# Order of the Vector engine's per-slot work in both GRU layers, and the mixture planner's reserved half-slots

A Trainium2 kernel in raw Bass, reviewed for correctness before it was run.

## The reference

~~~python
import numpy as np
import jax
import jax.numpy as jnp
def _softmax(x, axis=-1):
    return jax.nn.softmax(x, axis=axis)
def _gelu(x):
    return jax.nn.gelu(x, approximate=True)
def _silu(x):
    return jax.nn.silu(x)
def _sigmoid(x):
    return jax.nn.sigmoid(x)
def _layernorm(x, axis=-1, eps=1e-05):
    m = jnp.mean(x, axis=axis, keepdims=True)
    v = jnp.var(x, axis=axis, keepdims=True)
    return (x - m) / jnp.sqrt(v + eps)
def _scatter_add(tgt, idx, src, axis=0):
    return tgt.at[idx].add(src)
def _segment_sum(src, seg, n):
    return jax.ops.segment_sum(src, seg, n)
kernel_name = 'mk_cond_resid_d2_seqx_r4_e79b26'
def setup_inputs(seed: int=0):
    np.random.seed(seed)
    _w = jnp.asarray
    def _rec_inputs():
        import jax
        import jax.numpy as jnp
        _rk = jax.random.key(seed)
        x = -0.0003929 + 0.9999 * jax.random.normal(jax.random.fold_in(_rk, 1), (2, 1024, 256), jnp.float32)
        _lenS = 1024 - jax.random.randint(jax.random.fold_in(_rk, 7), (2,), 0, max(1, 1024 // 4) + 1, jnp.int32)
        _lenS2 = 1024 - jax.random.randint(jax.random.fold_in(_rk, 8), (2,), 0, max(1, 1024 // 4) + 1, jnp.int32)
        cond_1024 = 0.00513981 + 1.0024 * jax.random.normal(jax.random.fold_in(_rk, 11), (2, 256), jnp.float32)
        return (x, cond_1024)
    x, cond_1024 = _rec_inputs()
    def _L0_cond_setup():
        import jax, jax.numpy as jnp
        import numpy as np
        EMBED = 256
        HID = 256
        B, T = (32, 128)
        def _gru_layer(x, Wih, Whh, bih, bhh):
            H = Whh.shape[1]
            xg = jnp.einsum('bti,gi->tbg', x, Wih) + bih
            def step(h, xt):
                hg = h @ Whh.T + bhh
                xr, xz, xn = jnp.split(xt, 3, axis=-1)
                hr, hz, hn = jnp.split(hg, 3, axis=-1)
                r = jax.nn.sigmoid(xr + hr)
                z = jax.nn.sigmoid(xz + hz)
                n = jnp.tanh(xn + r * hn)
                h_new = (1.0 - z) * n + z * h
                return (h_new, h_new)
            h0 = jnp.zeros((x.shape[0], H), dtype=x.dtype)
            _, ys = jax.lax.scan(step, h0, xg)
            return jnp.transpose(ys, (1, 0, 2))
        key = jax.random.key(seed)
        ks = jax.random.split(key, 16)
        s_in = 1.0 / np.sqrt(EMBED)
        s_h = 1.0 / np.sqrt(HID)
        return {'x': jax.random.normal(ks[0], (B, T, EMBED), jnp.float32), 'context': jax.random.normal(ks[1], (B, HID), jnp.float32), 'W_in': jax.random.uniform(ks[2], (HID, EMBED), jnp.float32, -s_in, s_in), 'b_in': jax.random.uniform(ks[3], (HID,), jnp.float32, -s_in, s_in), 'Wih0': jax.random.uniform(ks[4], (3 * HID, HID), jnp.float32, -s_h, s_h), 'Whh0': jax.random.uniform(ks[5], (3 * HID, HID), jnp.float32, -s_h, s_h), 'bih0': jax.random.uniform(ks[6], (3 * HID,), jnp.float32, -s_h, s_h), 'bhh0': jax.random.uniform(ks[7], (3 * HID,), jnp.float32, -s_h, s_h), 'Wih1': jax.random.uniform(ks[8], (3 * HID, HID), jnp.float32, -s_h, s_h), 'Whh1': jax.random.uniform(ks[9], (3 * HID, HID), jnp.float32, -s_h, s_h), 'bih1': jax.random.uniform(ks[10], (3 * HID,), jnp.float32, -s_h, s_h), 'bhh1': jax.random.uniform(ks[11], (3 * HID,), jnp.float32, -s_h, s_h), 'W_out': jax.random.uniform(ks[12], (EMBED, HID), jnp.float32, -s_h, s_h), 'b_out': jax.random.uniform(ks[13], (EMBED,), jnp.float32, -s_h, s_h), 'W_gate': jax.random.uniform(ks[14], (HID, HID), jnp.float32, -s_h, s_h), 'b_gate': jax.random.uniform(ks[15], (HID,), jnp.float32, -s_h, s_h)}
    _L0_cond_all = _L0_cond_setup()
    _L0_cond_in = {k: v for k, v in _L0_cond_all.items() if k in ('W_in', 'b_in', 'Wih0', 'Whh0', 'bih0', 'bhh0', 'Wih1', 'Whh1', 'bih1', 'bhh1', 'W_out', 'b_out', 'W_gate', 'b_gate')}
    del _L0_cond_all
    def _L1_cond_setup():
        import jax, jax.numpy as jnp
        import numpy as np
        D, HS, HE, E, K = (256, 512, 256, 8, 2)
        B, T = (4, 256)
        N_SHARED = 1
        key = jax.random.key(seed)
        ks = jax.random.split(key, 9)
        g = lambda k, shape, s: jax.random.normal(k, shape, jnp.float32) * s
        return {'x': g(ks[0], (B, T, D), 1.0), 't_emb': g(ks[1], (B, D), 1.0), 'router_W': g(ks[2], (2 * D, E), 0.01), 'router_bias': jnp.zeros((E,), jnp.float32), 'w1': g(ks[3], (D, HS), 0.02), 'w3': g(ks[4], (D, HS), 0.02), 'w2': g(ks[5], (HS, D), 0.02), 'W1e': g(ks[6], (E, D, HE), 0.02), 'W2e': g(ks[7], (E, HE, D), 0.02)}
    _L1_cond_all = _L1_cond_setup()
    _L1_cond_in = {k: v for k, v in _L1_cond_all.items() if k in ('router_W', 'router_bias', 'w1', 'w3', 'w2', 'W1e', 'W2e')}
    del _L1_cond_all
    return {'x': x, 'cond_1024': cond_1024, 'L0_cond_W_in': _L0_cond_in['W_in'], 'L0_cond_b_in': _L0_cond_in['b_in'], 'L0_cond_Wih0': _L0_cond_in['Wih0'], 'L0_cond_Whh0': _L0_cond_in['Whh0'], 'L0_cond_bih0': _L0_cond_in['bih0'], 'L0_cond_bhh0': _L0_cond_in['bhh0'], 'L0_cond_Wih1': _L0_cond_in['Wih1'], 'L0_cond_Whh1': _L0_cond_in['Whh1'], 'L0_cond_bih1': _L0_cond_in['bih1'], 'L0_cond_bhh1': _L0_cond_in['bhh1'], 'L0_cond_W_out': _L0_cond_in['W_out'], 'L0_cond_b_out': _L0_cond_in['b_out'], 'L0_cond_W_gate': _L0_cond_in['W_gate'], 'L0_cond_b_gate': _L0_cond_in['b_gate'], 'L1_cond_router_W': _L1_cond_in['router_W'], 'L1_cond_router_bias': _L1_cond_in['router_bias'], 'L1_cond_w1': _L1_cond_in['w1'], 'L1_cond_w3': _L1_cond_in['w3'], 'L1_cond_w2': _L1_cond_in['w2'], 'L1_cond_W1e': _L1_cond_in['W1e'], 'L1_cond_W2e': _L1_cond_in['W2e']}
def reference(x, cond_1024, L0_cond_W_in, L0_cond_b_in, L0_cond_Wih0, L0_cond_Whh0, L0_cond_bih0, L0_cond_bhh0, L0_cond_Wih1, L0_cond_Whh1, L0_cond_bih1, L0_cond_bhh1, L0_cond_W_out, L0_cond_b_out, L0_cond_W_gate, L0_cond_b_gate, L1_cond_router_W, L1_cond_router_bias, L1_cond_w1, L1_cond_w3, L1_cond_w2, L1_cond_W1e, L1_cond_W2e):
    import jax
    import jax.numpy as jnp
    def _L0_cond_ref(x, context, W_in, b_in, Wih0, Whh0, bih0, bhh0, Wih1, Whh1, bih1, bhh1, W_out, b_out, W_gate, b_gate):
        import jax, jax.numpy as jnp
        import numpy as np
        EMBED = 256
        HID = 256
        B, T = (32, 128)
        def _gru_layer(x, Wih, Whh, bih, bhh):
            H = Whh.shape[1]
            xg = jnp.einsum('bti,gi->tbg', x, Wih) + bih
            def step(h, xt):
                hg = h @ Whh.T + bhh
                xr, xz, xn = jnp.split(xt, 3, axis=-1)
                hr, hz, hn = jnp.split(hg, 3, axis=-1)
                r = jax.nn.sigmoid(xr + hr)
                z = jax.nn.sigmoid(xz + hz)
                n = jnp.tanh(xn + r * hn)
                h_new = (1.0 - z) * n + z * h
                return (h_new, h_new)
            h0 = jnp.zeros((x.shape[0], H), dtype=x.dtype)
            _, ys = jax.lax.scan(step, h0, xg)
            return jnp.transpose(ys, (1, 0, 2))
        ctx = context[:, None, :]
        mixed = jnp.tanh(jnp.einsum('bte,he->bth', x, W_in) + b_in + ctx)
        h1 = _gru_layer(mixed, Wih0, Whh0, bih0, bhh0)
        h2 = _gru_layer(h1, Wih1, Whh1, bih1, bhh1)
        gate = jax.nn.sigmoid(jnp.einsum('bh,gh->bg', context, W_gate) + b_gate)
        gated = gate[:, None, :] * h2 + h2
        return jnp.einsum('bth,eh->bte', gated, W_out) + b_out
    def _L1_cond_ref(x, t_emb, router_W, router_bias, w1, w3, w2, W1e, W2e):
        import jax, jax.numpy as jnp
        import numpy as np
        D, HS, HE, E, K = (256, 512, 256, 8, 2)
        B, T = (4, 256)
        N_SHARED = 1
        Bb, Tt, C = x.shape
        xf = x.reshape(-1, C)
        tf = jnp.broadcast_to(t_emb[:, None, :], (Bb, Tt, C)).reshape(-1, C)
        N = xf.shape[0]
        shared = jax.nn.silu(xf @ w1) * (xf @ w3) @ w2
        s = jax.nn.sigmoid((jnp.concatenate([xf, tf], axis=-1) @ router_W).astype(jnp.float32))
        sel_scores = s + router_bias
        _, topk_idx = jax.lax.top_k(sel_scores, K)
        s_sel = jnp.take_along_axis(s, topk_idx, axis=1)
        denom = s_sel.sum(axis=1, keepdims=True)
        gates = jnp.where(denom > 1e-09, s_sel / (denom + 1e-09), 1.0 / K).astype(x.dtype)
        combine = jnp.zeros((N, E), x.dtype).at[jnp.arange(N)[:, None], topk_idx].add(gates)
        h = jax.nn.gelu(jnp.einsum('nc,ech->enh', xf, W1e), approximate=False)
        y = jnp.einsum('enh,ehc->enc', h, W2e)
        routed = jnp.einsum('ne,enc->nc', combine, y)
        return ((shared + routed) / (N_SHARED + K)).reshape(Bb, Tt, C)
    x = x + _L0_cond_ref(x, cond_1024, L0_cond_W_in, L0_cond_b_in, L0_cond_Wih0, L0_cond_Whh0, L0_cond_bih0, L0_cond_bhh0, L0_cond_Wih1, L0_cond_Whh1, L0_cond_bih1, L0_cond_bhh1, L0_cond_W_out, L0_cond_b_out, L0_cond_W_gate, L0_cond_b_gate)
    x = x + _L1_cond_ref(x, cond_1024, L1_cond_router_W, L1_cond_router_bias, L1_cond_w1, L1_cond_w3, L1_cond_w2, L1_cond_W1e, L1_cond_W2e)
    return x
_drawn_inputs = setup_inputs
def setup_inputs(seed=0):
    import zlib
    import numpy as np
    out = dict(_drawn_inputs(seed))
    spreads = {'L1_cond_router_bias': (0.0, 0.587)}
    factors = {'L0_cond_b_in': 8.0,
     'L0_cond_bih0': 3.219,
     'L0_cond_bhh0': 8.0,
     'L0_cond_bhh1': 3.757,
     'L0_cond_W_gate': 3.904,
     'L0_cond_b_gate': 60.505,
     'L1_cond_router_W': 8.0,
     'L1_cond_w1': 7.059,
     'L1_cond_w3': 6.929,
     'L1_cond_w2': 6.919,
     'L1_cond_W1e': 4.468,
     'L1_cond_W2e': 4.341}
    for name, (base, spread) in spreads.items():
        noise = np.random.default_rng([zlib.crc32(name.encode()), seed]).standard_normal(out[name].shape)
        drawn = base * np.exp(spread * noise) if base else spread * noise
        out[name] = jnp.asarray(drawn.astype(out[name].dtype))
    for name, factor in factors.items():
        out[name] = (out[name] * factor).astype(out[name].dtype)
    return out
~~~

## The kernel before

This version passed the check below.

Parts that the change does not touch are left out, as marked.

~~~python
from contextlib import ExitStack
import concourse.bass as bass
from concourse import mybir
from concourse.alu_op_type import AluOpType as ALU
ACT = mybir.ActivationFunctionType
AX = mybir.AxisListType
F32 = mybir.dt.float32
P = 128
B, T, D = 2, 1024, 256
KT = D // P
NQ = 4
U = D // NQ
UB = U // 32
NGATE = 4
CH = 16
ROWS = CH * B
GROUPS = 6 * [8 * CH] + [7 * CH, 5 * CH, 4 * CH]
LAG = CH + 3
SHORT = 56 * CH
ELT = 4
ROW = 2 + UB * ELT
STEP = B * ROW
HS, E, HE = 512, 8, 256
TB = 512
TG = max(GROUPS) * B
SH = HS // P
UNITS = [("s", i) for i in range(SH)] + [("e", i) for i in range(E)]
def places_biases(t):
    return CH <= t < T - CH
def r_first(l, t):
    s = t + LAG * l
    return s % CH not in ((0, 4, 8, 12) if s >= SHORT else (4, 12))
def projection_pieces(l):
    return {4: 0, 12: 1} if l == 0 else {0: 0, 1: 1}
def mixing_pieces():
    free = [s for s in range(1, GROUPS[0]) if s % CH > 2]
    pieces = [(i, q, kt) for i in range(KT, KT * B * T // TB) for q in range(2) for kt in range(KT)]
    return dict(zip(free, pieces))
class Mixture:
    def __init__(self, first, steps, window):
        self.first, self.end, self.steps, self.window = first, first + steps, steps, window
        self.begin = self.end + LAG + 5
        self.sparse = window >= GROUPS[0]
        self.pieces = range(2 if steps > 5 * CH else 1)
        self.y_done = f"y{KT - 1}{self.pieces[-1]}"
        self.ops = {k: [] for k in ("pe", "act", "dve")}
        self.when, self.value, self.engine, self.signals = {}, {}, {}, {}
    def transfer(self, name, after, took):
        self.when[name], self.engine[name], self.value[name] = self.when[after] + took, "spread", 32
        self.signals[name] = after
    def add(self, engine, name, waits, issue, beside=False, even=False):
        last = self.ops[engine][-1][0] if self.ops[engine] else -1
        gap = lambda w: 2 if engine == "pe" and self.engine[w] != "pe" else 0 if engine != "pe" and self.engine[w] == "pe" else 1
        h = max([self.when[w] + gap(w) for w in waits] + [last + (0 if beside else 1)])
        while self.busy(engine, h) or even and self.sparse and h % 2:
            h += 1
        assert h < 2 * self.window, (name, h)
        done_before = [n for n, e in self.engine.items() if e == engine and self.half(n) == h // self.window]
        self.when[name], self.engine[name], self.value[name] = h, engine, len(done_before) + 1
        self.ops[engine].append((h, name, waits, issue))
    def busy(self, engine, h):
        j, part = (h // 2 + self.begin) % CH, h % 2
        if engine == "pe":
            return j in projection_pieces(part ^ 1) or part == 1 and (self.sparse or self.window > 5 * CH and j % 8 != 6)
        if engine == "act":
            return ((j - LAG) if part else j) % CH == 2 or self.sparse and part == 1
        return (j, part) in ((13, 0), (1, 1), (2, 1))
    def half(self, name):
        return self.when[self.signals.get(name, name)] // self.window
    def total(self, engine, half):
        return sum(1 for n, e in self.engine.items() if e == engine and self.half(n) == half)
    def past_half(self, engine, half):
        mine = [o for o in self.ops[engine] if o[0] // self.window == half]
        late = [k for k, o in enumerate(mine) if any(self.half(w) != half for w in o[2])]
        if late or half == 0:
            k = max(late, default=0)
            return half, k + 1, mine[k][0]
        before = [o for o in self.ops[engine] if o[0] // self.window == half - 1]
        return half - 1, len(before), before[-1][0]
    def past_slot(self, half):
        return max(max(self.past_half(k, half)[2] for k in self.ops), half * self.window) // 2
def gru_moe_kernel(nc, a, out):
    with ExitStack() as ctx:
        def sb(name, *shape):
            return ctx.enter_context(nc.sbuf_tensor(name, list(shape), F32))
        def sem(name):
            return ctx.enter_context(nc.semaphore(name))
        w_in = sb("w_in", P, KT, D)
        w_x = [sb(f"w_x{l}", P, KT, NQ, 3 * U) for l in range(2)]
        w_h = [sb(f"w_h{l}", P, KT, NQ, 3 * U) for l in range(2)]
        biases = [sb(f"biases{l}", P, NGATE * U) for l in range(2)]
        w_out = sb("w_out", P, KT, D)
        w_gate = sb("w_gate", P, KT, D)
        w_r = sb("w_r", P, 2 * KT, E)
        w_1 = sb("w_1", P, KT, HS)
        w_3 = sb("w_3", P, KT, HS)
        w_2 = sb("w_2", P, SH, D)
        w_1e = sb("w_1e", P, E, KT, HE)
        w_2e = sb("w_2e", P, E, KT, D)
        b_in = sb("b_in", P, KT)
        b_out = sb("b_out", P, KT)
        b_gate = sb("b_gate", P, KT)
        b_r = sb("b_r", E, 1)
        cond = sb("cond", P, KT, B)
        ones = sb("ones", P, ROWS)
        x_t = sb("x_t", P, KT, T * B)
        mixed = sb("mixed", P, KT, T * B + ROWS)
        hist = sb("hist", P, KT, ROWS + T * B)
        w_b = [hist[:, 0, l * NQ * NGATE * U:(l + 1) * NQ * NGATE * U].rearrange("p (q u) -> p q u", q=NQ) for l in range(2)]
        in_bias = sb("in_bias", P, KT, B)
        gate_th = sb("gate_th", P, KT, B)
        gate1 = sb("gate1", P, KT, B)
        b_gate_half = sb("b_gate_half", P, KT)
        r_bias = sb("r_bias", E, B)
        stage = [sb(f"stage{l}", P, KT, ROWS) for l in range(2)]
        cells = [sb(f"cells{l}", P, CH * STEP) for l in range(2)]
        factors = [sb(f"factors{l}", P, STEP) for l in range(2)]
        r_pre = [sb(f"r_pre{l}", P, ROWS, UB) for l in range(2)]
        z_pre = [sb(f"z_pre{l}", P, ROWS, UB) for l in range(2)]
        n_second = [[sb(f"n_second{l}_{p}", P, ROWS, UB, 3) for p in range(2)] for l in range(2)]
        x2 = sb("x2", P, KT, TG)
        y = sb("y", P, KT, TG)
        NB = TG // 32
        score_th = sb("score_th", E, TG)
        scores = sb("scores", 32, 2, TG)
        by_tok = sb("by_tok", 32, 2, NB, 32)
        order = sb("order", 32, E)
        top = sb("top", 32, NB)
        rest = sb("rest", 32, NB, E)
        equal = sb("equal", 32, NB, E)
        lead = sb("lead", 32, NB)
        mask = sb("mask", 32, NB, E)
        sel = sb("sel", 32, NB, E)
        denom = sb("denom", 32, NB)
        big = sb("big", 32, NB)
        recip = sb("recip", 32, NB)
        tie = sb("tie", 32, NB)
        comb = sb("comb", 32, NB, 32)
        comb_t = sb("comb_t", P, TG)
        c_all = sb("c_all", P, E, TG)
        act_t = [sb(f"act_t{i}", P, KT, TG) for i in range(2)]
        mid = sb("mid", P, 2, TG)
        hid = [sb(f"hid{i}", P, KT, TG) for i in range(2)]
        weights = nc.dram_tensor("weights", (E, TG), F32, kind="Internal").ap()
        banks = [ctx.enter_context(nc.psum_tensor(f"bank{i}", [P, 512], F32)) for i in range(8)]
        r_sums = [[banks[l][:, p * U:(p + 1) * U] for p in range(2)] for l in range(2)]
        sums = [[banks[2 + l][:, p * NGATE * U:(p + 1) * NGATE * U] for p in range(2)] for l in range(2)]
        acc = banks[4][:, :].rearrange("p (m n) -> p m n", m=KT)
        ups = [banks[5 + i][:, :].rearrange("p (m n) -> p m n", n=TG) for i in range(2)]
        n_scan = [banks[l][:, 2 * U:2 * U + 3 * B * UB] for l in range(2)]
        n_first = [banks[7][:, 3 * ROWS * UB * l:3 * ROWS * UB * (l + 1)].rearrange("p (r b e) -> p r b e", b=UB, e=3) for l in range(2)]
        s_ld = sem("s_ld")
        s_xld = [sem(f"s_xld{i}") for i in range(B * T // TB)]
        s_bld = sem("s_bld")
        s_wld = [sem(f"s_wld{l}") for l in range(2)]
        s_mld = sem("s_mld")
        s_set = sem("s_set")
        s_bias = sem("s_bias")
        s_zero = sem("s_zero")
        s_mps = sem("s_mps")
        s_cps = sem("s_cps")
        s_mix = sem("s_mix")
        s_gate = sem("s_gate")
        s_stg = sem("s_stg")
        s_bps = sem("s_bps")
        s_bsb = sem("s_bsb")
        s_x0 = sem("s_x0")
        s_hist = sem("s_hist")
        KINDS = ("r", "pe", "turn", "for_n", "n", "for_h", "h", "pool", "bias", "x", "xn", "go")
        sets = [[{k: sem(f"s_{k}{l}_{p}") for k in KINDS} for p in range(2)] for l in range(2)]
        m_sets = [{k: sem(f"m_{k}_{p}") for k in ("pe", "dve", "act", "spread", "out", "go")} for p in range(2)]
        def numbers(semaphores):
            nums = [s.num for s in semaphores.values()]
            assert nums == list(range(nums[0], nums[0] + len(nums)))
            return range(nums[0], nums[0] + len(nums))
        first_loads = [(w_in, "w_in"), (b_in, "b_in"), (cond, "cond"), (w_gate, "w_gate"), (b_gate, "b_gate"), (w_r, "w_r")]
        gru_loads = [[(w_x[l], f"w_x{l}"), (w_h[l], f"w_h{l}")] for l in range(2)]
        late_loads = [(w_out, "w_out"), (w_1, "w_1"), (w_3, "w_3"), (w_2, "w_2"), (w_1e, "w_1e"), (w_2e, "w_2e"),
                      (b_out, "b_out"), (b_r, "b_r")]
        NTB = B * T // TB
        def load_x(sp, nb):
            sp.dma_start(x_t[:, :, nb * TB:(nb + 1) * TB], a["x_t"][:, :, nb * TB:(nb + 1) * TB]).then_inc(s_xld[nb], 16)
        def own_rows(j):
            return slice(B * j, B * j + B)
        def cell_part(ap, e):
            return ap.rearrange("p (r x) -> p r x", x=ROW)[:, :, 2 + e::ELT]
        def step_rows(l, j):
            return cells[l][:, j * STEP:(j + 1) * STEP]
        def step_cells(l, j, first=2):
            return cells[l][:, j * STEP + first:(j + 1) * STEP - 2 + first]
        def held(l):
            return cell_part(cells[l][:], 1).rearrange("p r k -> p k r")
        def state_tile(l, j, kt):
            return held(l)[:, kt, 0:B * (j + 1)]
        def schedule(s0, n):
            for s in range(s0, s0 + n):
                yield s, (s if s < T else None), (s - LAG if 0 <= s - LAG < T else None)
        def by_columns(pe, ps, w, x, start, stop):
            for g in range(NQ):
                strip = slice(32 * g, 32 * g + 32)
                mm = pe.matmul(ps[strip], w[:, strip], x, start=start, stop=stop, tile_position=(0, 32 * g),
                               skip_group_check=True)
            return mm
        def feature_tile(w, m):
            return w[:, m * P:(m + 1) * P]
        def mix_input(pe, i, q, kt):
            nb, m = divmod(i, KT)
            if q == kt == 0:
                if m == 0:
                    pe.wait_ge(s_xld[nb], 16)
                if i >= 3:
                    pe.wait_ge(s_mix, B * (i - 2))
            at = TB // 2 * q
            mm = by_columns(pe, banks[4 + i % 3][:, at:at + TB // 2], feature_tile(w_in[:, kt], m),
                            x_t[:, kt, nb * TB + at:nb * TB + at + TB // 2], q == kt == 0, kt == KT - 1)
            if q == 1 and kt == KT - 1:
                mm.then_inc(s_mps, 1)
        def place_biases(pe, l):
            for p in range(2):
                for g in range(NQ):
                    strip = slice(32 * g, 32 * g + 32)
                    pe.matmul(sums[l][p][strip], ones[:, :], w_b[l][:, g, :], start=p == 0, stop=False,
                              tile_position=(0, 32 * g), skip_group_check=True)
                    mm = pe.matmul(r_sums[l][p][strip], ones[:, :], w_b[l][:, g, 2 * U:3 * U], start=p == 0, stop=False,
                                   tile_position=(0, 32 * g), skip_group_check=True)
            mm.then_inc(s_bps, 1)
        def project_all(pe, l, p, kt):
            for g in range(NQ):
                mm = pe.matmul(sums[l][p][32 * g:32 * g + 32, U:], stage[l][:, kt, :], w_x[l][:, kt, g, :],
                               start=False, stop=False, tile_position=(0, 32 * g), skip_group_check=True)
            return mm
        def recur(pe, l, t):
            p, j = t // CH % 2, t % CH
            s = sets[l][p]
            if j:
                pe.wait_ge(s["h"], j)
            elif t >= CH:
                pe.wait_ge(sets[l][1 - p]["h"], CH)
            if j == 0:
                pe.wait_ge(sets[l][1 - p]["xn"], 1)
            if j == CH - 1 and (l == 0 or t < T - 1):
                pe.wait_ge(s["go"], 1)
            if r_first(l, t):
                for kt in range(KT):
                    for g in range(NQ):
                        mm = pe.matmul(r_sums[l][p][32 * g:32 * g + B * (j + 1)], state_tile(l, j, kt), w_h[l][:, kt, g, 2 * U:],
                                       start=False, stop=False, tile_position=(0, 32 * g), skip_group_check=True)
                mm.then_inc(s["r"], 1)
            if j == 3 and places_biases(t):
                pe.wait_ge(s["bias"], 1)
            width = 2 * U if r_first(l, t) else 3 * U
            for kt in range(KT):
                for g in range(NQ):
                    mm = pe.matmul(sums[l][p][32 * g:32 * g + B * (j + 1), 0:width], state_tile(l, j, kt), w_h[l][:, kt, g, 0:width],
                                   start=False, stop=False, tile_position=(0, 32 * g), skip_group_check=True)
            mm.then_inc(s["pe"], 1)
        def project_at(pe, l, s, staged):
            kt = projection_pieces(l)[s % CH]
            p = s // CH % 2
            t = s if l == 0 else s - 1 - LAG
            if kt == 0:
                pe.wait_ge(sets[0][p]["pool"], staged)
                if l == 1 and s // CH == 1:
                    pe.wait_ge(s_wld[1], 16 * len(gru_loads[1]))
                if t >= CH:
                    pe.wait_ge(sets[l][p]["bias"], 1)
            if t >= 0:
                pe.wait_ge(sets[l][p]["turn"], 2 * (t % CH) + 2)
            mm = project_all(pe, l, 1 - p, kt)
            if kt == KT - 1:
                mm.then_inc(sets[l][p]["x"], 1)
        def pe_slots(pe, s0, n, base):
            for s, t0, t1 in schedule(s0, n):
                j = s % CH
                if t0 is not None:
                    recur(pe, 0, t0)
                if s in MIXING:
                    mix_input(pe, *MIXING[s])
                if j in projection_pieces(1) and CH <= s < T + CH:
                    project_at(pe, 1, s, 1)
                mixture_at(pe, "pe", s, 0, base)
                if t1 is not None:
                    recur(pe, 1, t1)
                if j in projection_pieces(0) and s < T - CH:
                    project_at(pe, 0, s, 2)
                mixture_at(pe, "pe", s, 1, base)
        def blocks(ap):
            return ap.rearrange("p (b i) -> p b i", i=32)
        def take_r(v, l, p):
            v.tensor_copy(r_sums[l][p], sums[l][p][:, 2 * U:3 * U])
        def take_n(v, l, p):
            v.transpose(n_second[l][p][:, :, :, 2].rearrange("p i b -> p b i"),
                        blocks(sums[l][p][:, 3 * U:])).then_inc(sets[l][1 - p]["xn"], 1)
        def dve_turn_r(v, l, t):
            p, j = t // CH % 2, t % CH
            s = sets[l][p]
            if r_first(l, t):
                v.wait_ge(s["r"], sum(r_first(l, i) for i in range(t - j, t + 1)))
                at = r_sums[l][p]
            else:
                v.wait_ge(s["pe"], j + 1)
                at = sums[l][p][:, 2 * U:3 * U]
            if j == CH - 1 and t < T - 1:
                v.wait_ge(s["go"], 1)
            v.transpose(r_pre[l][:].rearrange("p i b -> p b i"), blocks(at)).then_inc(s["turn"], 1)
        def dve_turn_nz(v, l, t):
            p, j = t // CH % 2, t % CH
            s = sets[l][p]
            v.wait_ge(s["pe"], j + 1)
            if j == 0:
                v.wait_ge(sets[l][1 - p]["xn"], 1)
            v.transpose(n_first[l][:, :, :, 2].rearrange("p i b -> p b i"), blocks(sums[l][p][:, 0:U])).then_inc(s["for_n"], 1)
            v.transpose(z_pre[l][:].rearrange("p i b -> p b i"), blocks(sums[l][p][:, U:2 * U])).then_inc(s["turn"], 1)
        def dve_n(v, l, t):
            p, j = t // CH % 2, t % CH
            s = sets[l][p]
            own = own_rows(j)
            v.wait_ge(s["for_n"], 2 * (j + 1))
            v.tensor_tensor_scan(n_scan[l], n_first[l][:, own].rearrange("p i b e -> p (i b e)"),
                                 n_second[l][p][:, own].rearrange("p i b e -> p (i b e)"), 0.0, ALU.mult, ALU.add)\
                .then_inc(s["n"], 1)
        def dve_h(v, l, t):
            p, j = t // CH % 2, t % CH
            s = sets[l][p]
            v.wait_ge(s["for_h"], 2 * (j + 1))
            if j == CH // 2:
                v.wait_ge(s["pool"], 1)
            v.tensor_tensor_scan(step_cells(l, (j + 1) % CH, 0), factors[l][:, 2:], step_cells(l, j), 0.0, ALU.mult, ALU.add)\
                .then_inc(s["h"], 1)
        def dve_slots(v, s0, n, base):
            for s, t0, t1 in schedule(s0, n):
                c, j = divmod(s, CH)
                p = c % 2
                if t0 is not None and r_first(0, t0):
                    dve_turn_r(v, 0, t0)
                if 0 <= s - 1 - LAG < T:
                    dve_h(v, 1, s - 1 - LAG)
                if t0 is not None and not r_first(0, t0):
                    dve_turn_r(v, 0, t0)
                if t0 is not None:
                    dve_turn_nz(v, 0, t0)
                    if j == 13 and t0 < T - CH:
                        v.wait_ge(sets[0][p]["x"], 1)
                        take_r(v, 0, 1 - p)
                    dve_n(v, 0, t0)
                    if j == 13 and t0 < T - CH:
                        take_n(v, 0, 1 - p)
                mixture_at(v, "dve", s, 0, base)
                if t0 is not None:
                    dve_h(v, 0, t0)
                if t1 is not None:
                    dve_turn_r(v, 1, t1)
                    dve_turn_nz(v, 1, t1)
                if CH <= s < T + CH and j == 1:
                    v.wait_ge(sets[1][p]["x"], 1)
                    take_r(v, 1, 1 - p)
                if t1 is not None:
                    dve_n(v, 1, t1)
                if CH <= s < T + CH and j == 2:
                    take_n(v, 1, 1 - p)
                mixture_at(v, "dve", s, 1, base)
        def act_r(act, l, t):
            p, j = t // CH % 2, t % CH
            s = sets[l][p]
            own = own_rows(j)
            act.wait_ge(s["turn"], 2 * j + 1)
            if j == CH - 1 and t < T - 1:
                act.wait_ge(s["go"], 1)
            act.activation(n_second[l][p][:, own, :, 0], r_pre[l][:, own], ACT.Tanh, scale=0.5).then_inc(s["for_n"], 1)
        def act_zn(act, l, t):
            p, j = t // CH % 2, t % CH
            s = sets[l][p]
            act.wait_ge(s["turn"], 2 * j + 2)
            act.activation(cell_part(factors[l][:], 2), z_pre[l][:, own_rows(j)], ACT.Tanh, scale=0.5)
            act.wait_ge(s["n"], j + 1)
            n = n_scan[l].rearrange("p (i b e) -> p i b e", i=B, e=3)[:, :, :, 2:]
            to = step_rows(l, j).rearrange("p (i x) -> p i x", x=ROW)[:, :, 2:].rearrange("p i (b e) -> p i b e", e=ELT)[:, :, :, 0::2]
            act.activation(to, n.to_broadcast([P, B, UB, 2]), ACT.Tanh).then_inc(s["for_h"], 1)
            if j == 2 and places_biases(t):
                act.activation(sums[l][1 - p], biases[l][:], ACT.Identity).then_inc(s["bias"], 1)
        def mixed_tanh(act, i, b):
            nb, m = divmod(i, KT)
            if b == 0:
                act.wait_ge(s_mps, i + 1)
            act.activation(mixed[:, m, nb * TB + b:(nb + 1) * TB:B], banks[4 + i % 3][:, b::B], ACT.Tanh,
                           bias=in_bias[:, m, b:b + 1]).then_inc(s_mix, 1)
        def act_slots(act, s0, n, base):
            for s, t0, t1 in schedule(s0, n):
                done = MIXING[s - 1][0] if s - 1 in MIXING and MIXING[s - 1][1:] == (1, KT - 1) else None
                if t0 is not None:
                    act_r(act, 0, t0)
                if t0 is not None:
                    act_zn(act, 0, t0)
                if done is not None:
                    mixed_tanh(act, done, 0)
                mixture_at(act, "act", s, 0, base)
                if t1 is not None:
                    act_r(act, 1, t1)
                    act_zn(act, 1, t1)
                if done is not None:
                    mixed_tanh(act, done, 1)
                mixture_at(act, "act", s, 1, base)
        def pool_await(pool, l, t):
            p, j = t // CH % 2, t % CH
            if j:
                pool.wait_ge(sets[l][p]["h"], j)
            elif t:
                pool.wait_ge(sets[l][1 - p]["go"], 1)
                pool.wait_ge(sets[l][1 - p]["h"], CH)
        def pool_half(pool, l, t):
            p, j = t // CH % 2, t % CH
            pool.tensor_scalar(cell_part(step_rows(l, j), 3), cell_part(step_rows(l, j), 1), 0.5, None, ALU.mult)\
                .then_inc(sets[l][p]["for_h"], 1)
        HALF = ROWS // 2
        def copy_first(pool, to, l):
            pool.tensor_copy(to[:, :, 0:HALF], held(l)[:, :, B:HALF + B])
        def copy_second(pool, to, l, done):
            pool.tensor_copy(to[:, :, HALF:ROWS - B], held(l)[:, :, HALF + B:])
            pool.tensor_copy(to[:, :, ROWS - B:], held(l)[:, :, 0:B]).then_inc(done, 1)
        def gate_history(pool, mix, piece, done):
            kt, b = divmod(piece, B)
            rows = hist[:, kt, ROWS + mix.first * B + b:ROWS + mix.end * B:B]
            gated = pool.tensor_scalar(rows, rows, gate1[:, kt, b:b + 1], None, ALU.mult)
            if piece == KT * B - 1:
                gated.then_inc(done, 1)
        def pool_slots(pool, s0, n, base):
            for s, t0, t1 in schedule(s0, n):
                c, j = divmod(s, CH)
                p = c % 2
                if s <= T and j == 0:
                    pool_await(pool, 0, s)
                    copy_second(pool, stage[1][:], 0, sets[0][p]["pool"])
                if t0 is not None:
                    if j:
                        pool_await(pool, 0, t0)
                    pool_half(pool, 0, t0)
                    if j == CH // 2:
                        copy_first(pool, stage[1][:], 0)
                    if j == 0:
                        if c % (TB // ROWS) == TB // ROWS - 1 and c < T // CH - 1:
                            pool.wait_ge(s_mix, B * KT * ((c + 1) * ROWS // TB + 1))
                        pool.tensor_copy(stage[0][:], mixed[:, :, bass.ds(base + (c + 1) * ROWS, ROWS)])\
                            .then_inc(sets[0][p]["pool"], 1)
                if t1 is not None:
                    pool_await(pool, 1, t1)
                    pool_half(pool, 1, t1)
                    if t1 % CH == CH // 2:
                        at = (t1 + CH // 2) * B
                        copy_first(pool, hist[:, :, at:at + ROWS], 1)
                    if t1 % CH == 0:
                        now = sets[1][t1 // CH % 2]["pool"]
                        copy_second(pool, hist[:, :, t1 * B:t1 * B + ROWS], 1, now)
                    for mix in mixtures:
                        if 0 <= t1 - mix.end < KT * B:
                            done = sets[1][mix.end // CH % 2]["pool"]
                            if t1 == mix.end:
                                pool.wait_ge(done, 1)
                            gate_history(pool, mix, t1 - mix.end, done)
                if s == T + LAG:
                    pool.wait_ge(sets[1][1]["h"], CH)
                    copy_second(pool, hist[:, :, T * B:T * B + ROWS], 1, s_hist)
                    pool.wait_ge(s_hist, 1)
                    for piece in range(KT * B):
                        gate_history(pool, mixtures[-1], piece, s_hist)
        def sp_slots(sp, s0, n, base):
            for s, t0, t1 in schedule(s0, n):
                for l, t in ((0, t0), (1, t1)):
                    if t is not None and t % CH == 0:
                        p = t // CH % 2
                        now = sets[l][p]
                        sp.wait_ge(now["pe"], 1)
                        sp.wait_ge(now["turn"], 1)
                        sp.wait_ge(now["for_n"], 2)
                        sp.wait_ge(now["for_h"], 2)
                        sp.wait_ge(now["pool"], 2 - l)
                        sp.sem_clear(numbers(sets[l][1 - p]))
                        sp.sem_inc(now["go"], 1)
                mix = in_window(s)
                if mix is None:
                    continue
                m, n = s - mix.begin, mix.steps * B
                for half in range(2):
                    if m != mix.past_slot(half):
                        continue
                    for k in mix.ops:
                        in_set, count, _ = mix.past_half(k, half)
                        sp.wait_ge(m_sets[in_set][k], count)
                    sp.sem_clear(numbers(m_sets[1 - half]))
                    sp.sem_inc(m_sets[half]["go"], 1)
                spread = m_sets[mix.half("spread")]["spread"]
                if m == mix.when["comb_t"] // 2:
                    wait_for(sp, mix, "comb_t")
                    sp.dma_start(weights[:, 0:n], comb_t[0:E, 0:n]).then_inc(spread, 16)
                if m == mix.when["comb_t"] // 2 + 1:
                    sp.wait_ge(spread, 16)
                    sp.dma_start(c_all[:, :, 0:n], weights[:, 0:n].partition_broadcast(P)).then_inc(spread, 16)
                if m == mix.when[mix.y_done] // 2:
                    wait_for(sp, mix, mix.y_done)
                    sp.dma_start(out[:, :, mix.first * B:mix.end * B], y[:, :, 0:n]).then_inc(m_sets[1]["out"], 16)
                    sp.wait_ge(m_sets[1]["out"], 16)
        mixtures = [Mixture(sum(GROUPS[:g]), n, (GROUPS + GROUPS[-1:])[g + 1]) for g, n in enumerate(GROUPS)]
        def in_window(s):
            for mix in mixtures:
# ... lines 504 to 507 left out
        def wait_for(eng, mix, name):
            eng.wait_ge(m_sets[mix.half(name)][mix.engine[name]], mix.value[name])
        def mixture_at(eng, engine, s, part, base):
            mix = in_window(s)
            if mix is None:
                return
            h = (s - mix.begin) * 2 + part
            for at, name, waits, issue in mix.ops[engine]:
                if at != h:
# ... lines 517 to 519 left out
                half = h // mix.window
                if name == "out00" and mix is mixtures[0]:
                    eng.wait_ge(s_mld, 16 * len(late_loads))
                    eng.wait_ge(s_mix, B * NTB * KT)
                if name == "out00" and mix is not mixtures[0]:
                    eng.wait_ge(m_sets[1]["dve"], before(mix).value[before(mix).y_done])
                if name == "out00":
                    eng.wait_ge(sets[1][mix.end // CH % 2]["pool"] if mix is not mixtures[-1] else s_hist, 2)
                if mix.value[name] == mix.total(engine, half) and not (mix is mixtures[-1] and half == 1):
                    eng.wait_ge(m_sets[half]["go"], 1)
                issue(eng, mix.first * B).then_inc(m_sets[half][engine], 1)
# ... lines 531 to 534 left out
        TILES = dict(x2=x2, y=y, mid=mid, score_th=score_th, scores=scores, comb_t=comb_t, c_all=c_all)
        BLOCKS = dict(by_tok=by_tok, top=top, rest=rest, equal=equal, lead=lead, mask=mask, sel=sel, denom=denom, big=big,
# ... lines 537 to 542 left out
        def plan(mix, x2, y, mid, score_th, scores, comb_t, c_all, by_tok, top, rest, equal, lead, mask, sel, denom, big, recip,
                 tie, comb, acc, ups, act_t, hid):
            TG = mix.steps * B
            TH, NB = TG // len(mix.pieces), TG // 32
            LAST = mix.pieces[-1]
# ... lines 548 to 574 left out
            def nonlinear(u):
                kind, i = UNITS[u]
                bank, done = ups[u % 2], f"up{u}_{1}{KT - 1}"
                read = () if u < 2 or kind == "e" and mix is mixtures[-1] else (last_hid(u - 2),)
                if kind == "s":
                    mix.add("act", f"act{u}", (done,) + read, lambda act, col: act.activation(
# ... lines 581 to 592 left out
            def acted(u, m):
                if mix is not mixtures[-1]:
                    return act_t[u % 2][:, m]
                return mixed[:, m, TG * (u - SH):TG * (u - SH + 1)]
# ... lines 597 to 628 left out
            ROUTE = [
                ("s", "score1", lambda v, col: v.tensor_scalar(scores[0:E, 0], score_th[:], 0.5, 0.5, ALU.mult, ALU.add)),
                ("s_bias", "s", lambda v, col: v.tensor_scalar(scores[0:E, 1], scores[0:E, 0], b_r[:, 0:1], None, ALU.add)),
                ("tok0", "s", lambda v, col: v.transpose(flat(by_tok[:, 0]), scores[:, 0])),
                ("tok1", "s_bias", lambda v, col: v.transpose(flat(by_tok[:, 1]), scores[:, 1])),
# ... lines 634 to 638 left out
                ("denom", "sel", lambda v, col: v.tensor_reduce(denom[:], sel[:], AX.X, ALU.add)),
                ("big", "denom", lambda v, col: v.tensor_scalar(big[:], denom[:], 1e-9, None, ALU.is_gt)),
                ("dplus", "denom", lambda v, col: v.tensor_scalar(denom[:], denom[:], 1e-9, None, ALU.add)),
                ("recip", "dplus", lambda v, col: v.reciprocal(recip[:], denom[:])),
                ("tie", "big", lambda v, col: v.tensor_scalar(tie[:], big[:], -0.5, 0.5, ALU.mult, ALU.add)),
# ... lines 644 to 664 left out
            mix.transfer("spread", "comb_t", 12)
            if mix is mixtures[-1]:
                for u in range(SH, len(UNITS)):
                    up(u)
# ... lines 669 to 690 left out
        MIXING = mixing_pieces()
        END = mixtures[-1].begin + mixtures[-1].window
# ... lines 693 to 695 left out
        NSET = 9
# ... lines 697 to 740 left out
        def _(v):
# ... lines 742 to 754 left out
            v.wait_ge(s_ld, 16 * len(first_loads))
            v.tensor_scalar(b_gate_half[:], b_gate[:], 0.5, None, ALU.mult)
            for b in range(B):
                last = v.tensor_tensor(in_bias[:, :, b], b_in[:], cond[:, :, b], ALU.add)
# ... lines 759 to 807 left out
def kernel(**inputs):
# ... lines 809 to 812 left out
    R, Z, N = 0, 1, 2
# ... lines 814 to 825 left out
    for l in range(2):
        rows = _state_rows if l else _rows
        arrays[f"w_x{l}"] = rows(_gate_columns(i[f"L0_cond_Wih{l}"], (Z, R, N)))
        arrays[f"w_h{l}"] = _state_rows(_gate_columns(i[f"L0_cond_Whh{l}"], (N, Z, R)))
        arrays[f"b_x{l}"] = _gate_columns(i[f"L0_cond_bih{l}"], (Z, R, N))[None]
        arrays[f"b_h{l}"] = _gate_columns(i[f"L0_cond_bhh{l}"], (N, Z, R))[None]
    arrays = {k: np.ascontiguousarray(v) for k, v in arrays.items()}
    nc = bacc.Bacc("TRN2", target_bir_lowering=False, num_devices=1)
    a = {k: nc.dram_tensor(f"in_{k}", v.shape, F32, kind="ExternalInput").ap() for k, v in arrays.items()}
    out = nc.dram_tensor("out_y", (P, KT, T * B), F32, kind="ExternalOutput").ap()
# ... lines 836 to 840 left out
~~~

## The change

The change shortens the recurrent chain. In each slot the Vector engine now issues the `dve_n` scan directly after the gate transposes, so ScalarE can start the `n` tanh earlier, and the copies that prepare the next chunk's sums follow the scan. Layer 0's `take_n` moves from slot 13 to slot 14, so that one slot does not carry both copies. The mixture planner reserves half-slot (14, 0) in sparse windows to make room.

~~~diff
--- before.py
+++ after.py
@@ -63,9 +63,9 @@
         if engine == "pe":
             return j in projection_pieces(part ^ 1) or part == 1 and (self.sparse or self.window > 5 * CH and j % 8 != 6)
         if engine == "act":
             return ((j - LAG) if part else j) % CH == 2 or self.sparse and part == 1
-        return (j, part) in ((13, 0), (1, 1), (2, 1))
+        return (j, part) in ((13, 0), (1, 1), (2, 1)) or self.sparse and (j, part) == (14, 0)
     def half(self, name):
         return self.when[self.signals.get(name, name)] // self.window
     def total(self, engine, half):
         return sum(1 for n, e in self.engine.items() if e == engine and self.half(n) == half)
@@ -338,25 +338,25 @@
                 if t0 is not None and not r_first(0, t0):
                     dve_turn_r(v, 0, t0)
                 if t0 is not None:
                     dve_turn_nz(v, 0, t0)
+                    dve_n(v, 0, t0)
                     if j == 13 and t0 < T - CH:
                         v.wait_ge(sets[0][p]["x"], 1)
                         take_r(v, 0, 1 - p)
-                    dve_n(v, 0, t0)
-                    if j == 13 and t0 < T - CH:
+                    if j == 14 and t0 < T - CH:
                         take_n(v, 0, 1 - p)
                 mixture_at(v, "dve", s, 0, base)
                 if t0 is not None:
                     dve_h(v, 0, t0)
                 if t1 is not None:
                     dve_turn_r(v, 1, t1)
                     dve_turn_nz(v, 1, t1)
+                if t1 is not None:
+                    dve_n(v, 1, t1)
                 if CH <= s < T + CH and j == 1:
                     v.wait_ge(sets[1][p]["x"], 1)
                     take_r(v, 1, 1 - p)
-                if t1 is not None:
-                    dve_n(v, 1, t1)
                 if CH <= s < T + CH and j == 2:
                     take_n(v, 1, 1 - p)
                 mixture_at(v, "dve", s, 1, base)
         def act_r(act, l, t):
~~~

## The check

The check is the build for the chip, then a run in the instruction-level simulator with its race detector on. The run must end, and the outputs must be finite and agree with the reference within bounds. The ways it can end:

A. it passes
B. a data race: two accesses to the same memory (SBUF, PSUM or DRAM) that nothing orders, a PSUM bank conflict among them
C. a semaphore race: a wait that different increments can meet, or an increment or clear that is not ordered with a wait and can change what the wait sees
D. deadlock or hang: instructions wait on each other for ever, whether the build finds the cycle, the simulator stops, or the run times out
E. NaN or inf turns up in an output or on the way
F. wrong values: finite, but they differ from the reference by more than the check allows
G. a read of memory that was never written or still holds another tile's data, or an access out of bounds
H. the build refuses the kernel: no space, an operand or instruction that the hardware rules do not allow, or a check of the builder such as low-precision accumulation
I. the chip stops the program with an error

## The review, before the run

**PSUM layout.** U = 64, UB = 2, B = 2.
- Bank `l` holds `r_sums[l][0..1]` in columns 0–127 and `n_scan[l]` in columns 128–139 (`banks[l][:, 2 * U:2 * U + 3 * B * UB]`).
- Bank `2 + l` is filled by the two 256-column halves of `sums[l]`.
- Bank 7 holds both `n_first` tiles, which only VectorE uses in the code shown.
- `take_r` therefore reads bank `2 + l` and writes bank `l`, the bank ScalarE reads for the `n` tanh.

**`take_r` against the `n` tanh, layer 0 (least trusted).** `dve_n` writes `n_scan[0]` and increments `s["n"]`. ScalarE passes `act.wait_ge(s["n"], j + 1)` and reads `n_scan[0]` out of bank 0 on all 128 partitions.

Before the change, `take_r` stood ahead of `dve_n` in the Vector queue. The `n` increment therefore also covered its write to bank 0. Only `take_n` followed the scan, and it reads bank 2 and writes SBUF.

After the change the Vector queue at s = 13 is `dve_n(v, 0, 13)`, `v.wait_ge(sets[0][0]["x"], 1)`, `take_r(v, 0, 1)`.
- The `x` wait is met by PE's projection at slot 12, so it says nothing about ScalarE's read in slot 13.
- The first wait that covers that read is `v.wait_ge(s["for_h"], 2 * (j + 1))` in `dve_h`, and it comes after `take_r`.
- VectorE can thus write columns 64–127 of bank 0 while ScalarE reads columns 128–139 of the same bank.

The bytes are disjoint, but the Trainium skill's PSUM page says two engines must not be in one bank and quadrant together, whatever the columns, ScalarE against VectorE included. The overlap is also likely in time: the `n` increment releases ScalarE just as the Vector queue reaches `take_r`, a 64-column PSUM-to-PSUM copy.

**The same in layer 1.** At j = 1, `take_r(v, 1, 1 - p)` now follows `dve_n(v, 1, t1)`. It writes bank 1 while ScalarE reads `n_scan[1]`. The first case with a live t1 is s = 33, t1 = 14.

**The rest of the kernel keeps to bank exclusion.**
- PE's next r matmul into bank `l` waits for `s["h"]`, which follows `for_h` and so ScalarE's read.
- ScalarE's bias write to bank `2 + l` is awaited at j = 3 before PE returns to that bank.
- `r_sums` lies in another bank than `sums`, so VectorE can read r while PE writes `sums`.

**Moved `take_n`, layer 0.** It reads bank 2 in slot 14, after `turn_nz` has waited for `pe >= 15`. PE's `recur(0, 15)` waits for `h >= 15`, issued later on the Vector queue. No PE projection into `sums[0]` falls between slots 12 and 16. Safe.

**`n_second[0][1 - p]`.** Its last reader was the previous chunk's `dve_n`. In slot 14 ScalarE and the scan use parity p. Safe.

**`xn` count.** There is still one increment per chunk, now in slot 14. PE and VectorE wait for 1 at the next j = 0. SP clears that set only after `pe >= 1`, `for_n >= 2` and the other counts of the new chunk. Safe.

**`x` count.** One increment at j = 12 (layer 0) or j = 1 (layer 1), waited for once and cleared in the next chunk. Safe.

**`r_sums[0][1 - p]` before PE uses it.** `take_r` has no increment of its own, but `take_n` later on the same queue signals `xn`, and `dve_h` signals `h`. Safe.

**Deadlock.** The new order only moves the `x` wait after `dve_n`, and PE's projection does not depend on that scan. No cycle.

**Planner.** `busy` reserves one more half-slot in 32 for sparse windows, about 8 of 256. `assert h < 2 * self.window` could trip only if the plan was nearly full. Part of the plan is not shown, so a small build risk stays.

**Values.** The arithmetic and operands are unchanged, so no NaN, dtype or bounds concern appears.

Chances: A 5%, B 89%, C 1%, D 1%, E 0.5%, F 1%, G 0.5%, H 1.5%, I 0.5%.

Forecast: B.

## The result

The version failed with a data race.

~~~text
PsumBankConflict: PSUM bank conflict (core 0): Activation READ(bank0) and the earlier DVE WRITE(bank0) both use PSUM bank 0, partitions 0-31, and nothing orders them: the earlier instruction is DVE instruction #110 and engine Activation is only synchronized with DVE instructions through #109. Two engines may not access one 2048-byte PSUM bank within the same 32-partition quadrant at the same time, reads included and whether or not their bytes overlap (here partitions 0-127 on DVE and 0-127 on Activation): the bank is one single-ported RAM per partition and the hardware does not arbitrate. On trn2 the NEFF runs to completion and NRT reports TRAINIUM_NC_ERROR_TYPE_PSUM_COLLISION (NRT_EXEC_COMPLETED_WITH_ERR, code 1004), a colliding read can return corrupted data and a colliding Activation or DVE write is mostly dropped; measured for every pairing of a PE write, an Activation read or write and a DVE read or write in one block, clean across quadrants and across banks. Order the two with a semaphore wait, or put them on different banks. (neuron-cc's scheduler fences such pairs, in a pass concourse does not run; Tile serializes the accesses to each PSUM bank.)
Prior Instruction I-39469 : DVE TensorCopy wait:S[s_x0_0]>=1 out=[dt.float32@bank0_set+64:[[512, 128], [1, 64]]] in=[dt.float32@bank2_set+384:[[512, 128], [1, 64]]] 
Current Instruction I-60336 : ACT Activation wait:S[s_n0_0]>=14 out=[dt.float32@cells0_set+262:[[320, 128], [10, 2], [2, 4]]] in=[dt.float32@bank0_set+130:[[512, 128], [3, 4], [0, 2]], 0, 1, 0] func=ActivationFunctionType.Tanh  update:S[s_for_h0_0]++1
~~~

## The repair

A later version passed the same check. Against the failing version:

~~~diff
--- before.py
+++ after.py
@@ -141,19 +141,20 @@
         act_t = [sb(f"act_t{i}", P, KT, TG) for i in range(2)]
         mid = sb("mid", P, 2, TG)
         hid = [sb(f"hid{i}", P, KT, TG) for i in range(2)]
         weights = nc.dram_tensor("weights", (E, TG), F32, kind="Internal").ap()
         banks = [ctx.enter_context(nc.psum_tensor(f"bank{i}", [P, 512], F32)) for i in range(8)]
         r_sums = [[banks[l][:, p * U:(p + 1) * U] for p in range(2)] for l in range(2)]
         sums = [[banks[2 + l][:, p * NGATE * U:(p + 1) * NGATE * U] for p in range(2)] for l in range(2)]
         acc = banks[4][:, :].rearrange("p (m n) -> p m n", m=KT)
         ups = [banks[5 + i][:, :].rearrange("p (m n) -> p m n", n=TG) for i in range(2)]
-        n_scan = [banks[l][:, 2 * U:2 * U + 3 * B * UB] for l in range(2)]
+        SCAN = 2 * 3 * ROWS * UB
+        n_scan = [banks[7][:, SCAN + 3 * B * UB * l:SCAN + 3 * B * UB * (l + 1)] for l in range(2)]
         n_first = [banks[7][:, 3 * ROWS * UB * l:3 * ROWS * UB * (l + 1)].rearrange("p (r b e) -> p r b e", b=UB, e=3) for l in range(2)]
         s_ld = sem("s_ld")
         s_xld = [sem(f"s_xld{i}") for i in range(B * T // TB)]
         s_bld = sem("s_bld")
         s_wld = [sem(f"s_wld{l}") for l in range(2)]
         s_mld = sem("s_mld")
         s_set = sem("s_set")
         s_bias = sem("s_bias")
         s_zero = sem("s_zero")
~~~

## Why

**The lines.** The change moves `dve_n(v, 0, t0)` ahead of `take_r(v, 0, 1 - p)`, and in layer 1 `dve_n(v, 1, t1)` ahead of `take_r(v, 1, 1 - p)`. The layout turns that into a fault. `n_scan[l]` was `banks[l][:, 2 * U:2 * U + 3 * B * UB]`, columns 128–139 of bank `l`. `r_sums[l][1]` is columns 64–127 of the same bank. In an even chunk `take_r` writes the second (in an odd one `r_sums[l][0]`, columns 0–63), and ScalarE reads the first.

**Matching the message.**
- The DVE copy writes `bank0_set+64` and reads `bank2_set+384`. That is `r_sums[0][1]` from `sums[0][1][:, 2 * U:3 * U]` (256 + 128 = 384), so it is `take_r(v, 0, 1)` with p = 0.
- The Activation reads `bank0_set+130`, which is `n_scan[0]` at element e = 2. It waits `S[s_n0_0]>=14`, so j = 13.
- The number 110 fits the first chunk. Waits apart, layer 0 issues five Vector instructions a slot: 65 for slots 0–12, then four in slot 13, then `take_r` as the 70th. That leaves 40 for setup, part of which is not shown, and for any wait that counts by itself. By slot 45, the next slot 13 of an even chunk, at least 225 would stand ahead of it.

**Order of events.** The scan of `dve_n` increments `n`, and that releases the tanh. `take_r` is the next Vector instruction. Its own wait, `S[s_x0_0]>=1`, concerns PE's projection and says nothing about ScalarE. ScalarE is therefore synchronized through #109, the scan, and not through #110. The Vector queue waits for the tanh only later, at `v.wait_ge(s["for_h"], 2 * (j + 1))` in `dve_h`.

In the version before, `take_r` stood ahead of the scan, so the `n` increment covered it too. The tanh of the step before was already covered by that step's `dve_h`.

**The repair.** `n_scan` moves to bank 7. `SCAN` is 2·3·32·2 = 384, so the two tiles take columns 384–395 and 396–407, behind the `n_first` tiles and within 512. `take_r` touches banks 2 and 0 (3 and 1 in layer 1), while the tanh reads bank 7. The two may still overlap in time, but they no longer share a bank. This cures the conflict in both layers and does not merely silence the check.

Bank 7 gets a ScalarE reader, so its other users must be ordered against it.
- In layer 0, `dve_h(v, 0, t0)` waits for the tanh before layer 1's `dve_turn_nz` writes bank 7.
- In layer 1, `dve_h(v, 1, s - 1 - LAG)` comes before the next `dve_turn_nz(v, 0, t0)`. A `dve_turn_r` may stand before that wait, but it reads bank 0.
- No PE instruction shown writes bank 7.

**What has nothing to do with it.** The reserved half-slot (14, 0) in `busy` and the move of `take_n` to slot 14 play no part. `take_n` reads bank 2 and writes SBUF, and the repair leaves both as they are.

**Not settled.** The run stopped at layer 0, so layer 1's conflict follows from the code only. Putting `take_r` back ahead of `dve_n` should also remove the conflict, at the cost of a longer path to the tanh.

## On a chip

Yes, where the two accesses overlap in time: the run ends with status 1004 and the tanh can read corrupted values. The message says that a colliding DVE write is mostly dropped, but the PSUM page reports that a write colliding only with a read landed intact, and the `r_sums` copy collides only with the tanh's read. This rests on the Trainium skill's page "PSUM — Partial Sum Buffer" and on the tool message. No run on a chip is shown.

## The review in hindsight

The review named the fault, the site and the letter. The deciding step compared what the `n` increment covered before and after the move: "The `n` increment therefore also covered its write to bank 0." It then looked for the next wait that would cover ScalarE's read and found it in `dve_h`, after `take_r`. It also saw that the `x` wait orders the copy only against PE.

Listing the columns of each bank first made the shared bank visible, although the bytes are disjoint. The predicted slot, s = 13, agrees with the wait for 14 and with the count of Vector instructions. The layer 1 case it added was not reached by the run, but the repair moves that tile as well. No real flaw shows in the review.

## What to carry to other kernels

When instructions on one queue are reordered around one that increments a semaphore, list what that increment covered before and no longer covers. An instruction moved behind it can run beside whatever the increment releases. For PSUM, compare banks and quadrants, not bytes: disjoint columns of one bank and quadrant still conflict between two engines, reads included. If the overlap is wanted, put the two tiles in different banks, then check the new bank's other users for order.
